# A change to a kernel

A Trainium2 kernel in raw Bass. Each change is traced through the code before it is run; then its result is given, and at the end why.

## The inputs

From the reference program:

~~~python
kernel_name = 'mk_dlrm_tower_d1_rec_r8_8f3510'
~~~

The reference program's inputs, by name, type and shape:

~~~text
dense_ctx: float32 [1024, 16]
ids: int32 [1024, 32]
tbl_0: float32 [1000, 32]
tbl_1: float32 [125000, 32]
tbl_2: float32 [125000, 32]
tbl_3: float32 [12500, 32]
tbl_4: float32 [12500, 32]
tbl_5: float32 [1000, 32]
tbl_6: float32 [1000, 32]
tbl_7: float32 [1250, 32]
tbl_8: float32 [12500, 32]
tbl_9: float32 [12500, 32]
tbl_10: float32 [12500, 32]
tbl_11: float32 [1000, 32]
tbl_12: float32 [12500, 32]
tbl_13: float32 [1000, 32]
tbl_14: float32 [1000, 32]
tbl_15: float32 [12500, 32]
tbl_16: float32 [125000, 32]
tbl_17: float32 [1250, 32]
tbl_18: float32 [125000, 32]
tbl_19: float32 [1250, 32]
tbl_20: float32 [1250, 32]
tbl_21: float32 [12500, 32]
tbl_22: float32 [1000, 32]
tbl_23: float32 [12500, 32]
tbl_24: float32 [1000, 32]
tbl_25: float32 [1250, 32]
tbl_26: float32 [125000, 32]
tbl_27: float32 [1000, 32]
tbl_28: float32 [125000, 32]
tbl_29: float32 [1250, 32]
tbl_30: float32 [1250, 32]
tbl_31: float32 [1250, 32]
W_top1: float32 [272, 512]
b_top1: float32 [512]
W_top2: float32 [512, 256]
b_top2: float32 [256]
W_top3: float32 [256, 1]
L0_rec_filter_0: float32 [1, 1024, 128]
L0_rec_filter_1: float32 [1, 4096, 128]
~~~

## The kernel

This version passes the check below. Lines that stand in the diff are not repeated here, as marked.

~~~python
from contextlib import ExitStack
import numpy as np
import concourse.bass as bass
from concourse import mybir
ALU = mybir.AluOpType
ACT = mybir.ActivationFunctionType
AX = mybir.AxisListType
F32 = mybir.dt.float32
F32R = mybir.dt.float32r
I32 = mybir.dt.int32
P = 128
B, F, D, N = 1024, 32, 32, 128
GROUPS = B // P
CPG = 8
DPC = D // CPG
COLS = DPC * P
CHUNKS = GROUPS * CPG
# ... lines 18 to 32 stand in the diff
    if s < HEAD:
        return s + PER - HEAD
    k, j = divmod(s - HEAD, PER)
    return j + 2 if k == LAST else j
def decode(s):
    j = place(s)
# ... lines 39 to 89 stand in the diff
        zsum = sb("zsum", [P, 2, B])
        wt1_sb = sb("wt1_sb", [P, 2, H1])
        wt1d_sb = sb("wt1d_sb", [DENSE, H1])
        wt2_sb = sb("wt2_sb", [P, H1 // P, H2])
        wt3_sb = sb("wt3_sb", [P, H2 // P])
        bt1_sb = sb("bt1_sb", [P, H1 // P])
# ... lines 96 to 110 stand in the diff
        y_sb = ring[0:1, 6 * 512:8 * 512]
        ids_in, f1_in, f0_in, const_in, tower_in = (
# ... lines 113 to 141 stand in the diff
            sp.dma_start(wt3_sb[:], wt3).then_inc(tower_in, 16)
# ... lines 143 to 148 stand in the diff
        @block.gpsimd
        def _(pool):
            def load_ids(g):
                nc.gpsimd.tensor_copy(ids_now[:], ids_sb[:, g, :] if isinstance(g, int)
                                      else ids_sb[:, bass.ds(g, 1), :].rearrange("p a f -> p (a f)")
                                      ).then_inc(ids_ready, 1)
                pool.wait_ge(ids_ready, g + 1)
            def gather(f):
# ... lines 157 to 188 stand in the diff
                        gather(f)
            pool.wait_ge(ids_in, 16)
# ... lines 191 to 225 stand in the diff
            def store_e4(c):
                act.wait_ge(e4_spread, c + 1)
                nc.scalar.activation(e4[:], misc[:], ACT.Copy).then_inc(e4_ready, 1)
            def round_16(c):
                act.wait_ge(p16_ready, c + 1)
# ... lines 231 to 280 stand in the diff
            relu_c0(0, 0)
            for s in range(2, HEAD):
                round_step(s, static)
                if s == 3:
                    store_est(1, 1)
                if s == 5:
                    store_e4(1)
            with act.Fori(0, (CHUNKS - 2) // 2) as i:
                iteration(0, i)
# ... lines 290 to 302 stand in the diff
                    if half:
                        act.wait_ge(y_sum, 1)
                    nc.scalar.activation(h2[:, m], acc1[:, m], ACT.Relu,
                                         bias=bt2_sb[:, m:m + 1]).then_inc(h2_ready, 1)
                act.wait_ge(y_sum, half + 1)
                nc.scalar.activation(y_sb[:, 512 * half:512 * (half + 1)], acc0[0:1, :],
                                     ACT.Copy).then_inc(y_ready, 1)
        @block.vector
        def _(dve):
            def product(s, n):
                layer, c, item = decode(s)
# ... lines 314 to 339 stand in the diff
                    dve.wait_ge(x16_ready, c)
                nc.vector.tensor_tensor(p16[:], misc[:], e4[:], ALU.mult).then_inc(p16_ready, 1)
            def lo_16(c):
                dve.wait_ge(x16_hi, c + 1)
                nc.vector.tensor_tensor(x16[F:2 * F], p16[F:2 * F], x16[F:2 * F].bitcast(F32),
                                        ALU.subtract).then_inc(x16_ready, 1)
            def zslice(layer, g):
# ... lines 347 to 356 stand in the diff
                z = zslice(1, g)
                nc.vector.scalar_tensor_tensor(out=z, in0=acc1[:, parity], scalar=0.0, in1=z,
                                               op0=ALU.max, op1=ALU.add).then_inc(z1_added, 1)
            def iteration(k, base=None):
# ... lines 361 to 382 stand in the diff
            dve.wait_ge(split_hi, 1)
            nc.vector.tensor_tensor(f16[2 * F:3 * F], w0a_raw[2 * F:3 * F, 4, :],
                                    f16[2 * F:3 * F].bitcast(F32), ALU.subtract).then_inc(split_lo, 1)
            nc.vector.memset(f16[3 * F:4 * F].bitcast(F32), 0.0).then_inc(split_lo, 1)
            dve.wait_ge(split_hi, 2)
            nc.vector.tensor_tensor(f0l[:], w0a_raw[:, 0:4, :], f0h[:].bitcast(F32),
                                    ALU.subtract).then_inc(split_lo, 1)
            dve.wait_ge(split_hi, 3)
            nc.vector.tensor_tensor(f1l[:], w1_raw, f1h[:].bitcast(F32),
                                    ALU.subtract).then_inc(split_lo, 1)
            dve.wait_ge(consts_ready, 2)
# ... lines 394 to 410 stand in the diff
                iteration(1, i)
# ... lines 412 to 419 stand in the diff
            for half in range(2):
                for layer in range(2):
                    gs = slice(half * GROUPS // 2, (half + 1) * GROUPS // 2)
                    nc.vector.tensor_reduce(
                        zsum[:, layer, 512 * half:512 * (half + 1)].rearrange("p (g b) -> p g b", b=P),
                        zacc[:, layer, gs, :].rearrange("p g (d b) -> p g b d", b=P),
                        AX.X, ALU.add).then_inc(z_ready, 1)
        @block.tensor
# ... lines 428 to 464 stand in the diff
                pe.matmul(acc0[:], f16[:], x16[:], start=False, stop=True).then_inc(acc0_done, 1)
            def turn(c):
                pe.wait_ge(staged, c + 1)
# ... lines 468 to 474 stand in the diff
                pe.wait_ge(est_ready, c + 1)
                pe.matmul(misc[:], shift[:, 5], est[:, parity], start=True,
                          stop=True).then_inc(e4_spread, 1)
# ... lines 478 to 484 stand in the diff
                    products(s, n)
# ... lines 486 to 503 stand in the diff
            products(1, static)
            products_16(0)
            for s in range(2, 2 + AHEAD):
                spread_step(s, static)
            for s in range(2, HEAD):
                if s == 3:
                    turn(1)
                if s == 5:
                    spread_e4(1, 1)
                spread_step(s + AHEAD, static)
                products(s, static)
            with pe.Fori(0, (CHUNKS - 2) // 2) as i:
                iteration(0, i)
# ... lines 517 to 523 stand in the diff
                for m in range(H1 // P):
# ... lines 525 to 531 stand in the diff
                              stop=True).then_inc(h1_sum, 1)
                for m in range(H2 // P):
                    if half:
                        pe.wait_ge(h2_ready, m + 1)
                    for t in range(H1 // P):
                        if m == 0:
                            pe.wait_ge(h1_ready, 4 * half + t + 1)
                        mm = pe.matmul(acc1[:, m], wt2_sb[:, t, m * P:(m + 1) * P], h1[:, t],
                                       start=(t == 0), stop=(t == H1 // P - 1))
                    mm.then_inc(h2_sum, 1)
                if half:
                    pe.wait_ge(y_ready, 1)
                for t in range(H2 // P):
                    pe.wait_ge(h2_ready, 2 * half + t + 1)
                    mm = pe.matmul(acc0[0:1, :], wt3_sb[:, t:t + 1], h2[:, t],
# ... lines 547 to 562 stand in the diff
    from concourse.bass_utils import run_bass_kernel_spmd
    x = {k: np.asarray(v) for k, v in inputs.items()}
    f0 = x["L0_rec_filter_0"][0].reshape(F, F, N)
    f = np.arange(F)
    w0a = np.zeros((P, 5, N), np.float32)
    w0b = np.zeros((P, 4, N), np.float32)
    for s in range(16):
        r = slice((s % 4) * F, (s % 4 + 1) * F)
        w0a[r, s // 4] = f0[f, (f + s) % F]
        if s:
# ... lines 573 to 579 stand in the diff
        "dense_t": np.ascontiguousarray(x["dense_ctx"].T),
        "wt1": x["W_top1"][:2 * N], "wt1d": x["W_top1"][2 * N:], "wt2": x["W_top2"],
        "wt3": np.ascontiguousarray(x["W_top3"].reshape(H2 // P, P).T),
        "bt1": np.ascontiguousarray(x["b_top1"].reshape(H1 // P, P).T),
        "bt2": np.ascontiguousarray(x["b_top2"].reshape(H2 // P, P).T),
    }
    arrays = {f"in_{k}": np.ascontiguousarray(v) for k, v in arrays.items()}
    nc = bacc.Bacc("TRN2", target_bir_lowering=False, num_devices=1)
    ap = {k: nc.dram_tensor(k, v.shape, mybir.dt.from_np(v.dtype), kind="ExternalInput").ap()
          for k, v in arrays.items()}
    out = nc.dram_tensor("out", (B,), F32, kind="ExternalOutput").ap()
    build(nc, [ap[f"in_tbl_{i}"] for i in range(F)], ap["in_ids"], ap["in_w0a"], ap["in_w0b"],
          ap["in_w1"], ap["in_consts"], ap["in_dense_t"], ap["in_wt1"], ap["in_wt1d"], ap["in_wt2"],
          ap["in_wt3"], ap["in_bt1"], ap["in_bt2"], out)
    r = run_bass_kernel_spmd(nc, [arrays], core_ids=[0])
    return r.results[0]["out"].reshape(B, 1)
~~~

## The check

Each version is built for the chip and then run in the instruction-level simulator with its race detector on. The run must end, and the outputs must be finite and agree with the reference within bounds. A version can fail by a data race, a semaphore race, a deadlock, NaN or inf, wrong values, a read of memory that it has not written, or a refusal by the build. The simulator fills memory that was never written with NaN and refuses most reads of bytes that still belong to an earlier tile.

## Change 1, to the kernel above

~~~diff
--- before.py
+++ after.py
@@ -18,15 +18,18 @@
 LAST = CHUNKS - 1
 TILES0 = 4
 DENSE, H1, H2 = 16, 512, 256
-PAIRS = F // 2
-HALF = PAIRS // 2
+HPT, MPT = 4, 32
+HG, MG = F // HPT, N // MPT
+PAIRS = HG * MG // 2
+EARLY, LATE = 4, 12
 PER = 2 + PAIRS
-HEAD = 2 + HALF
+HEAD = 2 + EARLY
 STEPS = CHUNKS * PER
 AHEAD = 4
 DELTA = 2
-SPREADS, PRODS, HIS, LOS = 2, 4, 6, 4
-DVE_SUBS = (1, 4, 6, 9, 12, 14, 17)
+BANKS, PRODS, HIS, LOS = 4, 6, 4, 4
+POOL, DVE, FULL = range(3)
+KIND = [{"P": POOL, "D": DVE, "F": FULL}[x] for x in "PDPFPFPDFPPFPDFPFP"]
 def place(s):
     if s < 2:
         return s
@@ -39,51 +42,73 @@
     k = -1 if s < HEAD else (s - HEAD) // PER
     if j < 2:
         return 0, k + 1, j
-    if j < 2 + HALF:
-        return 1, k, j - 2 + HALF
-    return 1, k + 1, j - 2 - HALF
-def on_dve(s):
-    return place(s) in DVE_SUBS
-DVE_PER = len(DVE_SUBS)
-POOL_PER = PER - DVE_PER
-DVE_BEFORE = [0]
+    if j < 2 + LATE:
+        return 1, k, j - 2 + EARLY
+    return 1, k + 1, j - 2 - LATE
+def kind(s):
+    return KIND[place(s)]
+BEFORE = [[0, 0, 0]]
 for _s in range(STEPS):
-    DVE_BEFORE.append(DVE_BEFORE[-1] + on_dve(_s))
-def dve_before(s):
-    return DVE_BEFORE[s]
-def pool_before(s):
-    return s - DVE_BEFORE[s]
+    BEFORE.append([c + (kind(_s) == x) for x, c in enumerate(BEFORE[-1])])
+RATE = [KIND.count(x) for x in range(3)]
+SPLIT_RATE = RATE[POOL] + RATE[DVE]
+def before(s, x):
+    return BEFORE[s][x]
+def split_before(s):
+    return BEFORE[s][POOL] + BEFORE[s][DVE]
+def split_step(i):
+    s = i
+    while split_before(s + 1) <= i:
+        s += 1
+    return s
+BANK, FREED = [], []
+_last, _n = {}, 0
+for _s in range(STEPS):
+    _layer, _, _item = decode(_s)
+    _w = 2 if _layer == 0 else 1
+    if _layer == 1 and _item % 2:
+        BANK.append(BANK[-1])
+        FREED.append(None)
+    else:
+        BANK.append(_n % BANKS)
+        FREED.append(max((_last.get((_n + x) % BANKS, -1) for x in range(_w))))
+        _n += _w
+    for _x in range(_w):
+        _last[BANK[-1] + _x] = _s
 def last_step(chunk):
-    return HEAD + PER * chunk + (1 if chunk < LAST else -1) + HALF
+    return HEAD + PER * chunk + (1 if chunk < LAST else -1) + LATE
+FULL_ITEMS = [(j - 2 + EARLY if j < 2 + LATE else j - 2 - LATE) for j in range(2, PER) if KIND[j] == FULL]
 def build(nc, tables, ids, w0a, w0b, w1, consts, dense_t, wt1, wt1d, wt2, wt3, bt1, bt2, out):
     with ExitStack() as ctx:
         def sb(name, shape, dt=F32):
             return ctx.enter_context(nc.sbuf_tensor(name, shape, dt))
         def sem(name):
             return ctx.enter_context(nc.semaphore(name))
-        spread = ctx.enter_context(nc.psum_tensor("spread", [P, SPREADS, 2, COLS], F32))
+        espread = ctx.enter_context(nc.psum_tensor("espread", [P, BANKS, COLS], F32))
         acc1 = ctx.enter_context(nc.psum_tensor("acc1", [P, 2, COLS], F32))
         acc0 = ctx.enter_context(nc.psum_tensor("acc0", [P, COLS], F32))
         misc = ctx.enter_context(nc.psum_tensor("misc", [P, COLS], F32))
         prod = sb("prod", [P, PRODS, 2, COLS])
         hi = sb("hi", [P, HIS, 2, COLS], F32R)
         lo = sb("lo", [P, LOS, 2, COLS], F32R)
-        f1h = sb("f1h", [P, F, N], F32R)
-        f1l = sb("f1l", [P, F, N], F32R)
+        f1h = sb("f1h", [P, HG * MG, N], F32R)
+        f1l = sb("f1l", [P, HG * MG, N], F32R)
+        f1 = sb("f1", [P, len(FULL_ITEMS), 2, N])
         f0h = sb("f0h", [P, TILES0, N], F32R)
         f0l = sb("f0l", [P, TILES0, N], F32R)
         f16 = sb("f16", [P, N], F32R)
-        pick = sb("pick", [P, F, P], F32R)
+        pick = sb("pick", [P, HG, P], F32R)
         shift = sb("shift", [P, 6, P], F32R)
         ident = sb("ident", [P, P])
         ids_sb = sb("ids_sb", [P, GROUPS, F], I32)
         ids_now = sb("ids_now", [P, F], I32)
         rows = sb("rows", [P, F, D])
-        emb = sb("emb", [P, 2 * CPG, DPC, 2 * F], F32R)
-        stage = sb("stage", [P, DPC, 2, 2 * F])
+        emb = sb("emb", [P, 2, F, D])
+        stage = sb("stage", [P, DPC, 4, F], F32R)
         est = sb("est", [P, 2, COLS], F32R)
         e4 = sb("e4", [P, COLS])
-        c0 = sb("c0", [P, 2, COLS])
+        c0 = sb("c0", [P, COLS])
+        cspread = sb("cspread", [P, 2, MG, COLS])
         p16 = sb("p16", [P, COLS])
         x16 = sb("x16", [P, COLS], F32R)
         zacc = sb("zacc", [P, 2, GROUPS, COLS])
@@ -96,15 +121,15 @@
         bt2_sb = sb("bt2_sb", [P, H2 // P])
         dense_sb = sb("dense_sb", [DENSE, B])
         raw = zacc[:].rearrange("p a g c -> p (a g c)")
-        w1_raw = raw[:, 0:F * N].rearrange("p (h n) -> p h n", n=N)
+        w1_raw = raw[:, 0:HG * MG * N].rearrange("p (t n) -> p t n", n=N)
         at = F * N
         w0a_raw = raw[:, at:at + 5 * N].rearrange("p (t n) -> p t n", n=N)
         at += 5 * N
         w0b_raw = raw[:, at:at + 4 * N].rearrange("p (t n) -> p t n", n=N)
         at += 4 * N
-        pick_raw = raw[:, at:at + F]
-        at += F
-        shift_raw = raw[:, at:at + 6 * P].rearrange("p (t n) -> p t n", n=P)
+        const_raw = raw[:, at:at + (HG + 6) * P]
+        pick_raw = const_raw[:, 0:HG * P].rearrange("p (t n) -> p t n", n=P)
+        shift_raw = const_raw[:, HG * P:].rearrange("p (t n) -> p t n", n=P)
         ring = prod[:].rearrange("p a b c -> p (a b c)")
         h1 = ring[:, 0:4 * 512].rearrange("p (m c) -> p m c", c=512)
         h2 = ring[:, 4 * 512:6 * 512].rearrange("p (m c) -> p m c", c=512)
@@ -113,29 +138,38 @@
             sem(x) for x in ("ids_in", "f1_in", "f0_in", "const_in", "tower_in"))
         split_hi, f0_sum, split_lo, consts_ready, cleared = (
             sem(x) for x in ("split_hi", "f0_sum", "split_lo", "consts_ready", "cleared"))
-        ids_ready, gathered, emb_hi, emb_ready = (
-            sem(x) for x in ("ids_ready", "gathered", "emb_hi", "emb_ready"))
-        staged, turned, est_ready, e4_spread, e4_ready = (
-            sem(x) for x in ("staged", "turned", "est_ready", "e4_spread", "e4_ready"))
+        ids_ready, gathered, emb_ready = (sem(x) for x in ("ids_ready", "gathered", "emb_ready"))
+        stage_zero, stage_hi, staged, turned, est_ready, e4_spread, e4_ready = (
+            sem(x) for x in ("stage_zero", "stage_hi", "staged", "turned", "est_ready", "e4_spread", "e4_ready"))
         spread_ready, prod_ready, hi_ready, lo_pool, lo_dve, step_done = (
             sem(x) for x in ("spread_ready", "prod_ready", "hi_ready", "lo_pool", "lo_dve", "step_done"))
         s16_spread, p16_ready, x16_hi, x16_ready, acc0_done, c0_ready = (
             sem(x) for x in ("s16_spread", "p16_ready", "x16_hi", "x16_ready", "acc0_done", "c0_ready"))
+        cspread_in = [sem("cspread_in_even"), sem("cspread_in_odd")]
         z0_added, z1_added, z_ready = (sem(x) for x in ("z0_added", "z1_added", "z_ready"))
         h1_sum, h1_ready, h2_sum, h2_ready, y_sum, y_ready, stored = (
             sem(x) for x in ("h1_sum", "h1_ready", "h2_sum", "h2_ready", "y_sum", "y_ready", "stored"))
+        CSPREAD = 16 * MG * HPT
+        TOWER_IN = 16 * (len(FULL_ITEMS) + 7)
         def two(ap):
             return ap.unsqueeze(1).to_broadcast([P, 2, COLS])
+        def emb_chunk(c):
+            g = c // CPG
+            if isinstance(c, int):
+                return emb[:, g % 2, :, c % CPG * DPC:(c % CPG + 1) * DPC].rearrange("p f d -> p d f")
+            return emb[:, bass.ds(g % 2, 1), :, bass.ds((c % CPG) * DPC, DPC)].rearrange(
+                "p a f d -> p d (a f)")
         block = ctx.enter_context(nc.Block())
         @block.sync
         def _(sp):
             sp.dma_start(ids_sb[:], ids.rearrange("(g p) f -> p g f", p=P)).then_inc(ids_in, 16)
-            sp.dma_start(raw[:, F * N + 9 * N:F * N + 9 * N + F + 6 * P],
-                         consts[:, 0:F + 6 * P]).then_inc(const_in, 16)
-            sp.dma_start(ident[:], consts[:, F + 6 * P:]).then_inc(const_in, 16)
+            sp.dma_start(const_raw, consts[:, 0:(HG + 6) * P]).then_inc(const_in, 16)
+            sp.dma_start(ident[:], consts[:, (HG + 6) * P:]).then_inc(const_in, 16)
             sp.dma_start(w0a_raw, w0a).then_inc(f0_in, 16)
             sp.dma_start(w0b_raw, w0b).then_inc(f0_in, 16)
             sp.dma_start(w1_raw, w1).then_inc(f1_in, 16)
+            for i, item in enumerate(FULL_ITEMS):
+                sp.dma_start(f1[:, i], w1[:, 2 * item:2 * item + 2]).then_inc(tower_in, 16)
             sp.dma_start(wt1_sb[:], wt1.rearrange("(t p) n -> p t n", p=P)).then_inc(tower_in, 16)
             sp.dma_start(wt1d_sb[:], wt1d).then_inc(tower_in, 16)
             sp.dma_start(wt2_sb[:], wt2.rearrange("(t p) n -> p t n", p=P)).then_inc(tower_in, 16)
@@ -143,6 +177,19 @@
             sp.dma_start(bt1_sb[:], bt1).then_inc(tower_in, 16)
             sp.dma_start(bt2_sb[:], bt2).then_inc(tower_in, 16)
             sp.dma_start(dense_sb[:], dense_t).then_inc(tower_in, 16)
+            def spread_c0(c, parity, used):
+                sp.wait_ge(c0_ready, c + 1)
+                if used is not None:
+                    sp.wait_ge(prod_ready, used)
+                for mg in range(MG):
+                    for r in range(HPT):
+                        sp.dma_start(cspread[MPT * r:MPT * (r + 1), parity, mg, :],
+                                     c0[MPT * mg:MPT * (mg + 1), :]).then_inc(cspread_in[parity], 16)
+            spread_c0(0, 0, None)
+            spread_c0(1, 1, None)
+            with sp.Fori(0, (CHUNKS - 2) // 2) as i:
+                for c in (2, 3):
+                    spread_c0(i * 2 + c, c % 2, i * (2 * PER) + last_step(c - 2) + 1)
             sp.wait_ge(y_ready, 2)
             sp.dma_start(out.unsqueeze(0), y_sb).then_inc(stored, 16)
             sp.wait_ge(stored, 16)
@@ -157,32 +204,25 @@
                 nc.gpsimd.indirect_dma_start(
                     rows[:, f, :], None, tables[f],
                     bass.IndirectOffsetOnAxis(ap=ids_now[:, f:f + 1], axis=0)).then_inc(gathered, 16)
-            def split_rows(g, parity, first=False):
+            def keep_rows(g, parity):
                 pool.wait_ge(gathered, (g + 1) * (16 * F))
-                if not first:
+                if not (isinstance(g, int) and g < 2):
                     pool.wait_ge(staged, (g - 1) * CPG)
-                src = rows[:].rearrange("p f d -> p d f")
-                if isinstance(parity, int):
-                    half = emb[:, CPG * parity:CPG * (parity + 1), :, :]
-                else:
-                    half = emb[:, bass.ds(parity * CPG, CPG), :, :]
-                half = half.rearrange("p c d x -> p (c d) x")
-                nc.gpsimd.tensor_copy(half[:, :, 0:F], src).then_inc(emb_hi, 1)
-                pool.wait_ge(emb_hi, g + 1)
-                nc.gpsimd.tensor_tensor(half[:, :, F:2 * F], src, half[:, :, 0:F].bitcast(F32),
-                                        ALU.subtract).then_inc(emb_ready, 1)
-                pool.wait_ge(emb_ready, g + 1)
+                half = emb[:, parity] if isinstance(parity, int) else \
+                    emb[:, bass.ds(parity, 1)].rearrange("p a f d -> p (a f) d")
+                nc.gpsimd.dma_start(half, rows[:]).then_inc(emb_ready, 16)
             def sub(s, base=None, per=0):
                 def n(rate, const):
                     return const if base is None else base * (rate * per) + const
-                pool.wait_ge(hi_ready, n(PER, s + 1))
-                if s >= LOS:
-                    pool.wait_ge(step_done, n(PER, s + 1 - LOS))
-                nc.gpsimd.tensor_tensor(lo[:, s % LOS], prod[:, s % PRODS],
-                                        hi[:, s % HIS].bitcast(F32), ALU.subtract).then_inc(lo_pool, 1)
+                i = split_before(s)
+                pool.wait_ge(hi_ready, n(SPLIT_RATE, i + 1))
+                if i >= LOS:
+                    pool.wait_ge(step_done, n(PER, split_step(i - LOS) + 1))
+                nc.gpsimd.tensor_tensor(lo[:, i % LOS], prod[:, s % PRODS],
+                                        hi[:, i % HIS].bitcast(F32), ALU.subtract).then_inc(lo_pool, 1)
             def iteration(k, fields, base=None, per=0):
-                js = range(HALF if k == LAST else PER)
-                mine = [s for s in (HEAD + k * PER + j for j in js) if not on_dve(s)]
+                js = range(LATE if k == LAST else PER)
+                mine = [s for s in (HEAD + k * PER + j for j in js) if kind(s) == POOL]
                 for i, s in enumerate(mine):
                     sub(s, base, per)
                     for f in fields[len(fields) * i // len(mine):len(fields) * (i + 1) // len(mine)]:
@@ -191,35 +231,33 @@
             load_ids(0)
             for f in range(F):
                 gather(f)
-            split_rows(0, 0, first=True)
+            keep_rows(0, 0)
+            pool.wait_ge(emb_ready, 16)
             load_ids(1)
             for s in range(HEAD):
-                if not on_dve(s):
+                if kind(s) == POOL:
                     sub(s)
-            for k in range(6):
-                iteration(k, range(6 * k, min(6 * k + 6, F)))
-            split_rows(1, 1, first=True)
+            for k in range(5):
+                iteration(k, range(F * k // 5, F * (k + 1) // 5))
+            keep_rows(1, 1)
+            iteration(5, range(0))
             with pool.Fori(0, GROUPS - 2) as i:
+                pool.wait_ge(emb_ready, i * 16 + 32)
                 load_ids(i + 2)
                 for m in range(CPG):
-                    fields = range(5 * m, min(5 * m + 5, F))
-                    iteration(6 + m, fields, i, CPG)
-                split_rows(i + 2, i % 2)
+                    iteration(6 + m, range(F * m // 7, F * (m + 1) // 7) if m < 7 else range(0), i, CPG)
+                    if m == 6:
+                        keep_rows(i + 2, i % 2)
             for k in range(6 + CPG * (GROUPS - 2), CHUNKS):
                 iteration(k, range(0))
         @block.scalar
         def _(act):
-            def stage_chunk(c, ring_at, group):
-                act.wait_ge(emb_ready, group + 1)
-                if not (isinstance(c, int) and c == 0):
+            def stage_chunk(c):
+                static = isinstance(c, int)
+                act.wait_ge(emb_ready, (c // CPG + 1) * 16)
+                if not (static and c == 0):
                     act.wait_ge(turned, c)
-                src = emb[:].bitcast(F32).rearrange("p a d x -> p (a d x)")
-                size = DPC * 2 * F
-                src = (src[:, bass.ds(ring_at * size, size)] if not isinstance(ring_at, int)
-                       else src[:, ring_at * size:(ring_at + 1) * size])
-                src = src.rearrange("p (d x) -> p d x", d=DPC)
-                nc.scalar.activation(stage[:], src.unsqueeze(2).to_broadcast([P, DPC, 2, 2 * F]),
-                                     ACT.Copy).then_inc(staged, 1)
+                nc.scalar.activation(stage[:, :, 0, :], emb_chunk(c), ACT.Copy).then_inc(stage_hi, 1)
             def store_est(c, parity):
                 act.wait_ge(turned, c + 1)
                 nc.scalar.activation(est[:, parity], misc[:], ACT.Copy).then_inc(est_ready, 1)
@@ -231,50 +269,52 @@
                 if not (isinstance(c, int) and c == 0):
                     act.wait_ge(acc0_done, c)
                 nc.scalar.activation(x16[:], p16[:], ACT.Copy).then_inc(x16_hi, 1)
-            def relu_c0(c, parity, used=None):
+            def relu_c0(c, parity):
                 act.wait_ge(acc0_done, c + 1)
-                if used is not None:
-                    act.wait_ge(prod_ready, used)
-                nc.scalar.activation(c0[:, parity], acc0[:], ACT.Relu).then_inc(c0_ready, 1)
+                if not (isinstance(c, int) and c == 0):
+                    act.wait_ge(z0_added, c + 1)
+                    act.wait_ge(cspread_in[1 - parity], ((c - 1) // 2 + 1) * (16 * MG * HPT))
+                nc.scalar.activation(c0[:], acc0[:], ACT.Relu).then_inc(c0_ready, 1)
             def round_step(s, n):
+                if kind(s) == FULL:
+                    return
+                i = split_before(s)
                 act.wait_ge(prod_ready, n(PER, s + 1))
-                if s >= HIS:
-                    act.wait_ge(step_done, n(PER, s + 1 - HIS))
-                nc.scalar.activation(hi[:, s % HIS], prod[:, s % PRODS], ACT.Copy).then_inc(hi_ready, 1)
+                if i >= HIS:
+                    act.wait_ge(step_done, n(PER, split_step(i - HIS) + 1))
+                nc.scalar.activation(hi[:, i % HIS], prod[:, s % PRODS], ACT.Copy).then_inc(hi_ready, 1)
             def iteration(k, base=None):
                 def n(rate, const):
                     return const if base is None else base * (rate * 2) + const
-                for j in range(HALF if k == LAST else PER):
+                for j in range(LATE if k == LAST else PER):
                     s = HEAD + k * PER + j
                     round_step(s, n)
                     j = place(s)
                     if j == 2 and k < LAST:
                         round_16(n(1, k + 1))
-                    if j == 5 and k + 2 < CHUNKS:
-                        c = n(1, k + 2)
-                        stage_chunk(c, c % (2 * CPG), c // CPG)
+                    if j == 7 and k + 2 < CHUNKS:
+                        stage_chunk(n(1, k + 2))
                     if j == 6 and k < LAST:
-                        relu_c0(n(1, k + 1), (k + 1) % 2, n(PER, last_step(k - 1) + 1))
-                    if j == 9 and k + 2 < CHUNKS:
+                        relu_c0(n(1, k + 1), (k + 1) % 2)
+                    if j == 12 and k + 2 < CHUNKS:
                         store_est(n(1, k + 2), k % 2)
-                    if j == 12 and k + 2 < CHUNKS:
+                    if j == 15 and k + 2 < CHUNKS:
                         store_e4(n(1, k + 2))
             def static(rate, const):
                 return const
             act.wait_ge(const_in, 32)
             nc.scalar.activation(shift[:], shift_raw, ACT.Copy).then_inc(consts_ready, 1)
-            nc.scalar.activation(pick[:], pick_raw.unsqueeze(2).to_broadcast([P, F, P]),
-                                 ACT.Copy).then_inc(consts_ready, 1)
+            nc.scalar.activation(pick[:], pick_raw, ACT.Copy).then_inc(consts_ready, 1)
             act.wait_ge(f0_in, 32)
             nc.scalar.activation(f16[:], w0a_raw[:, 4, :], ACT.Copy).then_inc(split_hi, 1)
             act.wait_ge(f0_sum, 1)
             nc.scalar.activation(f0h[:], w0a_raw[:, 0:4, :], ACT.Copy).then_inc(split_hi, 1)
             act.wait_ge(f1_in, 16)
             nc.scalar.activation(f1h[:], w1_raw, ACT.Copy).then_inc(split_hi, 1)
-            stage_chunk(0, 0, 0)
+            stage_chunk(0)
             store_est(0, 0)
             store_e4(0)
-            stage_chunk(1, 1, 0)
+            stage_chunk(1)
             round_step(0, static)
             round_step(1, static)
             round_16(0)
@@ -290,13 +330,13 @@
                 iteration(1, i)
             iteration(LAST - 1)
             iteration(LAST)
-            act.wait_ge(tower_in, 16 * 7)
+            act.wait_ge(tower_in, TOWER_IN)
             for half in range(2):
                 for m in range(H1 // P):
                     act.wait_ge(h1_sum, 4 * half + m + 1)
                     if half:
                         act.wait_ge(h2_sum, 2)
-                    nc.scalar.activation(h1[:, m], spread[:, m // 2, m % 2], ACT.Relu,
+                    nc.scalar.activation(h1[:, m], espread[:, m], ACT.Relu,
                                          bias=bt1_sb[:, m:m + 1]).then_inc(h1_ready, 1)
                 for m in range(H2 // P):
                     act.wait_ge(h2_sum, 2 * half + m + 1)
@@ -314,26 +354,33 @@
                 dve.wait_ge(spread_ready, n(PER, s + 1))
                 if s >= PRODS:
                     old = s - PRODS
-                    if on_dve(old):
-                        dve.wait_ge(lo_dve, n(DVE_PER, dve_before(old) + 1))
-                    else:
-                        dve.wait_ge(lo_pool, n(POOL_PER, pool_before(old) + 1))
+                    used, rate = {POOL: (lo_pool, RATE[POOL]), DVE: (lo_dve, RATE[DVE]),
+                                  FULL: (step_done, PER)}[kind(old)]
+                    count = old if kind(old) == FULL else before(old, kind(old))
+                    dve.wait_ge(used, n(rate, count + 1))
                 if layer == 0:
                     if item == 0:
                         dve.wait_ge(e4_ready, n(1, c + 1))
-                    other = e4[:]
+                    a, b = espread[:, BANK[s]:BANK[s] + 2], two(e4[:])
                 else:
                     if item == 0:
-                        dve.wait_ge(c0_ready, n(1, c + 1))
-                    other = c0[:, c % 2]
-                nc.vector.tensor_tensor(prod[:, s % PRODS], spread[:, s % SPREADS], two(other),
-                                        ALU.mult).then_inc(prod_ready, 1)
+                        dve.wait_ge(cspread_in[c % 2], n(CSPREAD // 2, CSPREAD * (c // 2 + 1)))
+                    mg = 2 * (item % 2)
+                    a, b = two(espread[:, BANK[s]]), cspread[:, c % 2, mg:mg + 2]
+                nc.vector.tensor_tensor(prod[:, s % PRODS], a, b, ALU.mult).then_inc(prod_ready, 1)
             def sub(s, n):
-                dve.wait_ge(hi_ready, n(PER, s + 1))
-                if s >= LOS:
-                    dve.wait_ge(step_done, n(PER, s + 1 - LOS))
-                nc.vector.tensor_tensor(lo[:, s % LOS], prod[:, s % PRODS],
-                                        hi[:, s % HIS].bitcast(F32), ALU.subtract).then_inc(lo_dve, 1)
+                if kind(s) != DVE:
+                    return
+                i = split_before(s)
+                dve.wait_ge(hi_ready, n(SPLIT_RATE, i + 1))
+                if i >= LOS:
+                    dve.wait_ge(step_done, n(PER, split_step(i - LOS) + 1))
+                nc.vector.tensor_tensor(lo[:, i % LOS], prod[:, s % PRODS],
+                                        hi[:, i % HIS].bitcast(F32), ALU.subtract).then_inc(lo_dve, 1)
+            def stage_lo(c):
+                dve.wait_ge(stage_hi, c + 1)
+                nc.vector.tensor_tensor(stage[:, :, 1, :], emb_chunk(c), stage[:, :, 0, :].bitcast(F32),
+                                        ALU.subtract).then_inc(staged, 1)
             def product_16(c):
                 dve.wait_ge(s16_spread, c + 1)
                 if not (isinstance(c, int) and c == 0):
@@ -347,10 +394,11 @@
                 if isinstance(g, int):
                     return zacc[:, layer, g, :]
                 return zacc[:, layer, bass.ds(g, 1), :].rearrange("p a c -> p (a c)")
-            def add_z0(c, parity, g):
+            def add_z0(c, g):
+                dve.wait_ge(c0_ready, c + 1)
                 dve.wait_ge(z0_added, c + 1)
                 z = zslice(0, g)
-                nc.vector.tensor_tensor(z, c0[:, parity], z, ALU.add).then_inc(z0_added, 1)
+                nc.vector.tensor_tensor(z, c0[:], z, ALU.add).then_inc(z0_added, 1)
             def add_z1(c, parity, g, done):
                 dve.wait_ge(step_done, done)
                 dve.wait_ge(z1_added, c + 1)
@@ -361,22 +409,24 @@
                 def n(rate, const):
                     return const if base is None else base * (rate * 2) + const
                 c = n(1, k)
-                for j in range(HALF if k == LAST else PER):
+                for j in range(LATE if k == LAST else PER):
                     s = HEAD + k * PER + j
                     product(s, n)
-                    if on_dve(s - DELTA):
-                        sub(s - DELTA, n)
+                    sub(s - DELTA, n)
                     j = place(s)
                     if j == 2 and k < LAST:
                         product_16(n(1, k + 1))
                     if j == 4 and k < LAST:
                         lo_16(n(1, k + 1))
-                    if j == 7:
-                        add_z0(c, k % 2, c // CPG)
-                    if j == 15:
+                    if j == 9 and k < LAST:
+                        add_z0(n(1, k + 1), n(1, k + 1) // CPG)
+                    if j == 11 and k + 2 < CHUNKS:
+                        stage_lo(n(1, k + 2))
+                    if j == 17:
                         add_z1(c, k % 2, c // CPG, n(PER, last_step(k) + 1))
             def static(rate, const):
                 return const
+            nc.vector.memset(stage[:, :, 2:4, :].bitcast(F32), 0.0).then_inc(stage_zero, 1)
             dve.wait_ge(f0_in, 32)
             nc.vector.tensor_tensor(w0a_raw[:, 0:4, :], w0a_raw[:, 0:4, :], w0b_raw,
                                     ALU.add).then_inc(f0_sum, 1)
@@ -394,17 +444,18 @@
             dve.wait_ge(split_lo, 4)
             nc.vector.memset(zacc[:, 0], 0.0).then_inc(z0_added, 1)
             nc.vector.memset(zacc[:, 1], 0.0).then_inc(z1_added, 1)
+            stage_lo(0)
             product(0, static)
             product(1, static)
             product_16(0)
-            if on_dve(0):
-                sub(0, static)
-            if on_dve(1):
-                sub(1, static)
+            sub(0, static)
+            sub(1, static)
             lo_16(0)
+            add_z0(0, 0)
+            stage_lo(1)
             for s in range(2, HEAD):
                 product(s, static)
-                if s - DELTA >= 2 and on_dve(s - DELTA):
+                if s - DELTA >= 2:
                     sub(s - DELTA, static)
             with dve.Fori(0, (CHUNKS - 2) // 2) as i:
                 iteration(0, i)
@@ -412,8 +463,7 @@
             iteration(LAST - 1)
             iteration(LAST)
             for s in range(STEPS - DELTA, STEPS):
-                if on_dve(s):
-                    sub(s, static)
+                sub(s, static)
             add_z1(LAST, LAST % 2, GROUPS - 1, STEPS)
             dve.wait_ge(z0_added, CHUNKS + 1)
             dve.wait_ge(z1_added, CHUNKS + 1)
@@ -428,37 +478,49 @@
         def _(pe):
             def spread_step(s, n):
                 layer, c, item = decode(s)
-                if s >= SPREADS:
-                    pe.wait_ge(prod_ready, n(PER, s + 1 - SPREADS))
+                if FREED[s] is None:
+                    return
+                if FREED[s] >= 0:
+                    pe.wait_ge(prod_ready, n(PER, FREED[s] + 1))
                 if layer == 0 and item == 0:
                     pe.wait_ge(est_ready, n(1, c + 1))
-                for i in range(2):
-                    lhs = shift[:, 2 * item + i] if layer == 0 else pick[:, 2 * item + i]
-                    mm = pe.matmul(spread[:, s % SPREADS, i], lhs, est[:, c % 2], start=True, stop=True)
-                mm.then_inc(spread_ready, 1)
+                if layer == 0:
+                    pe.matmul(espread[:, BANK[s]], shift[:, 2 * item], est[:, c % 2],
+                              start=True, stop=True)
+                    pe.matmul(espread[:, BANK[s] + 1], shift[:, 2 * item + 1], est[:, c % 2],
+                              start=True, stop=True).then_inc(spread_ready, 1)
+                else:
+                    pe.matmul(espread[:, BANK[s]], pick[:, item // 2], est[:, c % 2],
+                              start=True, stop=True).then_inc(spread_ready, 2)
                 if layer == 0 and item == 1:
                     pe.wait_ge(e4_ready, n(1, c + 1))
                     pe.matmul(misc[:], shift[:, 4], est[:, c % 2], start=True,
                               stop=True).then_inc(s16_spread, 1)
             def products(s, n):
                 layer, c, item = decode(s)
-                if on_dve(s):
-                    pe.wait_ge(lo_dve, n(DVE_PER, dve_before(s) + 1))
+                x = kind(s)
+                if x == FULL:
+                    pe.wait_ge(prod_ready, n(PER, s + 1))
                 else:
-                    pe.wait_ge(lo_pool, n(POOL_PER, pool_before(s) + 1))
+                    pe.wait_ge(lo_dve if x == DVE else lo_pool, n(RATE[x], before(s, x) + 1))
                 if layer == 0 and item == 0 and not (s < HEAD):
                     pe.wait_ge(c0_ready, n(1, c))
                 if layer == 1 and item == 0 and not (s < HEAD):
                     pe.wait_ge(z1_added, n(1, c))
                 wh, wl = (f0h, f0l) if layer == 0 else (f1h, f1l)
                 acc = acc0[:] if layer == 0 else acc1[:, c % 2]
+                q = split_before(s)
                 for i in range(2):
                     w = 2 * item + i
-                    h, l = hi[:, s % HIS, i], lo[:, s % LOS, i]
+                    stop = layer == 1 and w == HG * MG - 1
+                    if x == FULL:
+                        mm = pe.matmul(acc, f1[:, FULL_ITEMS.index(item), i], prod[:, s % PRODS, i],
+                                       start=(w == 0), stop=stop)
+                        continue
+                    h, l = hi[:, q % HIS, i], lo[:, q % LOS, i]
                     pe.matmul(acc, wl[:, w], h, start=(w == 0), stop=False)
                     pe.matmul(acc, wh[:, w], l, start=False, stop=False)
-                    mm = pe.matmul(acc, wh[:, w], h, start=False,
-                                   stop=(layer == 1 and w == F - 1))
+                    mm = pe.matmul(acc, wh[:, w], h, start=False, stop=stop)
                 mm.then_inc(step_done, 1)
             def products_16(c):
                 pe.wait_ge(x16_ready, c + 1)
@@ -468,7 +530,7 @@
                 if not (isinstance(c, int) and c == 0):
                     pe.wait_ge(p16_ready, c)
                 for d in range(DPC):
-                    src = stage[:, d].rearrange("p r x -> p (r x)")
+                    src = stage[:, d].bitcast(F32).rearrange("p r x -> p (r x)")
                     t = pe.transpose(misc[:, d * P:(d + 1) * P], src, ident[:])
                 t.then_inc(turned, 1)
             def spread_e4(c, parity):
@@ -478,7 +540,7 @@
             def iteration(k, base=None):
                 def n(rate, const):
                     return const if base is None else base * (rate * 2) + const
-                for j in range(HALF if k == LAST else PER):
+                for j in range(LATE if k == LAST else PER):
                     s = HEAD + k * PER + j
                     if s + AHEAD < STEPS:
                         spread_step(s + AHEAD, n)
@@ -486,18 +548,20 @@
                     j = place(s)
                     if j == 2 and k < LAST:
                         products_16(n(1, k + 1))
-                    if j == 5 and k + 2 < CHUNKS:
+                    if j == 8 and k + 2 < CHUNKS:
                         turn(n(1, k + 2))
-                    if j == 8 and k + 2 < CHUNKS:
+                    if j == 11 and k + 2 < CHUNKS:
                         spread_e4(n(1, k + 2), k % 2)
             def static(rate, const):
                 return const
             pe.wait_ge(const_in, 32)
             pe.wait_ge(consts_ready, 2)
+            pe.wait_ge(stage_zero, 1)
             turn(0)
             spread_e4(0, 0)
             spread_step(0, static)
             spread_step(1, static)
+            pe.wait_ge(tower_in, TOWER_IN)
             pe.wait_ge(split_hi, 3)
             pe.wait_ge(split_lo, 4)
             products(0, static)
@@ -517,7 +581,7 @@
                 iteration(1, i)
             iteration(LAST - 1)
             iteration(LAST)
-            pe.wait_ge(tower_in, 16 * 7)
+            pe.wait_ge(tower_in, TOWER_IN)
             for half in range(2):
                 cols = slice(512 * half, 512 * (half + 1))
                 pe.wait_ge(z_ready, 2 * half + 2)
@@ -525,7 +589,7 @@
                     ms = slice(m * P, (m + 1) * P)
                     if half:
                         pe.wait_ge(h1_ready, m + 1)
-                    o = spread[:, m // 2, m % 2]
+                    o = espread[:, m]
                     pe.matmul(o, wt1_sb[:, 0, ms], zsum[:, 0, cols], start=True, stop=False)
                     pe.matmul(o, wt1_sb[:, 1, ms], zsum[:, 1, cols], start=False, stop=False)
                     pe.matmul(o, wt1d_sb[:, ms], dense_sb[:, cols], start=False,
@@ -547,16 +611,14 @@
                                    start=(t == 0), stop=(t == H2 // P - 1))
                 mm.then_inc(y_sum, 1)
 def layout_constants():
-    k = np.arange(P)
-    out = np.zeros((P, F + 7 * P), np.float32)
-    half = k < 2 * F
-    out[:, :F] = (k[:, None] % F == np.arange(F)[None, :]) & half[:, None]
-    col = np.arange(P)
-    for t in range(6):
-        s = 4 * t + col // F if t < 4 else np.full(P, 16 if t == 4 else 0)
-        src = (col % F + s) % F
-        out[:, F + t * P:F + (t + 1) * P] = (k[:, None] % F == src[None, :]) & half[:, None]
-    out[:, F + 6 * P:] = np.eye(P)
+    k, col = np.arange(P), np.arange(P)
+    takes = [HPT * hg + col // MPT for hg in range(HG)]
+    takes += [(col % F + 4 * t + col // F) % F for t in range(TILES0)]
+    takes += [(col % F + 16) % F, col % F]
+    out = np.zeros((P, (HG + 7) * P), np.float32)
+    for t, f in enumerate(takes):
+        out[:, t * P:(t + 1) * P] = (k[:, None] % F == f[None, :]) & (k[:, None] < 2 * F)
+    out[:, (HG + 6) * P:] = np.eye(P)
     return out
 def kernel(**inputs):
     import concourse.bacc as bacc
@@ -573,7 +635,8 @@
             w0b[r, s // 4] = f0[(f + s) % F, f]
     for r in range(4):
         w0a[r * F:(r + 1) * F, 4] = f0[f, (f + 16) % F]
-    w1 = np.ascontiguousarray(x["L0_rec_filter_1"][0].reshape(F, N, N).transpose(1, 0, 2))
+    w1 = x["L0_rec_filter_1"][0].reshape(HG, HPT, MG, MPT, N).transpose(1, 3, 0, 2, 4)
+    w1 = w1.reshape(P, HG * MG, N)
     arrays = {f"tbl_{i}": x[f"tbl_{i}"] for i in range(F)}
     arrays |= {
         "ids": x["ids"], "w0a": w0a, "w0b": w0b, "w1": w1, "consts": layout_constants(),
~~~

### Trace

1. The diff, in its order.
- Constants: PAIRS=16, PER=18, HEAD goes from 10 to 6, LATE=12. BANKS=4, PRODS=6, HIS=LOS=4, and the KIND table is new.
- decode, the counters BEFORE/split_step, and the BANK/FREED tables.
- Buffers: espread (4 banks), f1, pick, emb, stage, c0, cspread.
- Raw views, semaphores (stage_zero, stage_hi, cspread_in) and emb_chunk.
- SP: f1 loads and spread_c0.
- Pool: keep_rows, sub and the gather spacing.
- ACT: stage_chunk, relu_c0, round_step and moved places.
- DVE: product, sub, stage_lo, add_z0.
- PE: spread_step, products, turn and moved places.
- Host: layout_constants and the w1 order.

2. Periods. KIND has P at 0,2,4,6,9,10,12,15,17, D at 1,7,13 and F at 3,5,8,11,14,16. The counts are 9, 3 and 6, so SPLIT_RATE=12. 12%4=0 and 18%6=0, so the slots repeat per chunk. STEPS=64*18=1152, and HEAD+63*18+12 is also 1152. The counts agree.

3. Banks. espread 4, acc1 2, acc0 1 and misc 1 make 8 banks. s=0 takes 0,1; s=1 takes 2,3; s=2,3 share 0; s=4,5 share 1; s=6 takes 2,3; s=7 takes 0,1. A period adds 2*2+8=12 to `_n`, so a layer 0 pair always starts at 2 or 0 and never runs past bank 3. s=24 takes 2,3 again. FREED[10]=6 and FREED[28]=24, which is periodic. Could an overwrite beat a read? `pe.wait_ge(prod_ready, n(PER, FREED[s] + 1))` covers the last reader of each bank.

4. Space. In bytes per partition: prod 24576, hi/lo/f1h/f1l 65536, f1 6144, f0h/f0l/f16 4608, pick/shift/ident 7680, ids 1152, rows 4096, emb 8192, stage 2048, est 4096, e4/c0 4096, cspread 16384, p16/x16 4096, zacc 32768, zsum 8192, wt1/wt1d/wt2 10240, dense 4096, small vectors 32. The sum is 208032 against 212992 (the roughly 208 KiB that the Trainium skill's SBUF page leaves usable), so it fits. The raw views use 4096+1152+1792=7040 of 8192 elements. y_sb ends at 4096 of the ring's 6144.

5. Layer 1 arithmetic. w=2*item+i gives hg=item//2 and mg=2*(item%2)+i. product uses `mg = 2 * (item % 2)` and PE uses `pick[:, item // 2]`. The w1 transpose puts (HPT, MPT) on partitions, and cspread partition 32r+m holds c0[32*mg+m]. These match.

6. cspread and c0. SP waits on prod_ready 20 for chunk 2 (last_step(0)=19), so the old copy has been read. relu_c0(c) waits z0_added c+1 and the full 256 per chunk on the other parity. Can two chunks in flight fill one count? relu_c0(c+1) waits for chunk c's spread, so chunk c+2's DMAs cannot overlap it. That is what the DMA page of the Trainium skill requires: only the full count means landed.

7. emb and rows. keep_rows(g) waits for all gathers, and for g>=2 on staged (g-1)*8. load_ids(1) follows emb_ready 16, and the loop waits i*16+32. Rows are not overwritten early. stage thirds and quarters are zeroed before `pe.wait_ge(stage_zero, 1)`.

8. PE in the start-up. The head changed from 10 to 6, while the head loop itself is unchanged text:
`for s in range(2, HEAD):` / `if s == 3: turn(1)` / `if s == 5: spread_e4(1, 1)` / `spread_step(s + AHEAD, static)`.
With AHEAD=4 the trip s=2 calls spread_step(6). Which step is that? place(6): 6>=HEAD, divmod(0,18)=(0,0), place 0. decode gives k=0 and returns (0, 1, 0): layer 0, chunk 1, item 0. FREED[6]=1, so it is not None, and prod_ready 2 is reachable. Next comes `if layer == 0 and item == 0: pe.wait_ge(est_ready, n(1, c + 1))`, a wait for est_ready 2.

9. Who raises est_ready to 2? ACT's `store_est(0, 0)` gives 1. The second is `store_est(1, 1)` at s==3 of ACT's head loop. It begins with `act.wait_ge(turned, c + 1)`, turned 2. turned is incremented only by the last transpose of turn. turn(0) gives 1, and turn(1) stands in PE's trip s=3, behind the blocked wait of trip s=2 in the same queue. No other engine increments turned. ACT waits on PE and PE waits on ACT, with no alternative source.

10. Could an omitted line call turn(1) earlier? From `products(1, static)` through the head loop the PE text is printed. Before it, the diff prints turn(0), spread_e4(0, 0), spread_step(0), spread_step(1) and products(0), with only waits between. With the old HEAD=10 the first chunk 1 step was 10, spread in trip s=6, after both turn(1) and spread_e4(1, 1). The new HEAD moves it ahead of them.

11. The next trip has the same shape. s=3 calls spread_step(7), layer 0 item 1, which waits e4_ready 2, while spread_e4(1, 1) stands in trip s=5. So even past turn(1) the queue would stop again.

12. Does anything earlier fail? PE reaches trip s=2 after products(0), products(1) and products_16(0). Those need split_hi 3, split_lo 4, tower_in, lo_pool 1 (step 0 is P), lo_dve 1 (step 1 is D, `sub(1, static)`) and x16_ready. Each has its producer ahead: DVE does stage_lo(0), the products, sub(1), lo_16(0). stage_lo(1) needs stage_hi 2, and ACT issues stage_chunk(1) once turned is 1. spread_step(2) to (5) need prod_ready 1 only. No earlier stop or unordered access appears.

13. Steady state, briefly. turn(k+2) at place 8 waits for DVE's stage_lo at place 11, whose product needs slot place 5 (step_done) and a spread issued at place 6. It can proceed. The trouble is confined to the head.

14. Weighing. The space, bank and count checks close. The wait of step 8 is certain on every schedule: PE stands on est_ready 2 while ACT stands on turned 2. The forecast is a hang in the start-up, before the first loop.

Verdict before the run: it deadlocks (chance of passing: 3 in 100).

### Result

The version deadlocked.

~~~text
DeadlockException: Deadlock detected!
simulate(): machine quiescent with 21 timeline(s) still parked — deadlock:
  Core 0: PE waits for ACT, ACT waits for PE.
  The program has branches, so an instruction said to be still to come may never run.
  Core 0: PE is stuck at I-2407 (Matmult, kernel.py:488): est_ready (Sem117) is 1 and must be >= 2. ACT I-1472 (Activation, kernel.py:263) would add 1, but ACT is stuck at it; 2 more instructions would add to it.
  Core 0: ACT is stuck at I-1472 (Activation, kernel.py:263): turned (Sem116) is 1 and must be >=
~~~

## Trying a fix

Steps 8 to 10 found this. PE at est_ready 1 of 2 is spread_step(6) in trip s=2; ACT at turned 1 is store_est(1, 1), whose bound the message cuts off. Step 11's e4_ready wait is the same slip, so spread_e4(1, 1) must move ahead too.

~~~diff
--- before.py
+++ after.py
@@ -570,9 +570,7 @@
             for s in range(2, 2 + AHEAD):
                 spread_step(s, static)
+            turn(1)
+            spread_e4(1, 1)
             for s in range(2, HEAD):
-                if s == 3:
-                    turn(1)
-                if s == 5:
-                    spread_e4(1, 1)
                 spread_step(s + AHEAD, static)
                 products(s, static)
~~~

turn(1) needs staged 2 and p16_ready 1, both reachable after products_16(0). spread_e4(1, 1) needs est_ready 2: ACT first needs prod_ready 4, which spreads 2 to 5, already queued, allow. store_e4(1) then follows prod_ready 6, before any new step_done. No buffer or count changes, and misc keeps its guards. The remaining risk is a second fault in the steady loops or the values, hidden until now by the early stop. Chance of passing: 85 in 100.

The patched version passed the check.

The run confirms that the two moved calls together break the start-up cycle and that the later loops finish with right values; the patched version was not run on a chip. It cures the fault. ACT's head loop needs no change. Neither move was tested alone.

## Why change 1 failed

The rule comes from the code and the message: an increment later in a queue cannot satisfy an earlier wait in it, nor can one on another engine that waits for that later increment. Before the change, step 10 was the first of chunk 1 and was spread in trip s=6, after both calls. A chip would hang too, as these are the program's own waits.

The trace in hindsight. Steps 8 and 9 decided it, and they hold. The recounts of FREED[6]=1, FREED[10]=6, 1152 steps, 208032 bytes and 256 per cspread chunk hold as well.

Step 12, that nothing stops earlier, is settled for PE and ACT by where the message finds them. Step 11's second stop is real by the code but was not reached; the patched version removes it as well. Step 13's view that the steady state proceeds is borne out by the patched version, which leaves those loops as they were. Step 10 rested on printed context, not on left-out lines.

To carry over. When a change shortens a pipeline's prologue but keeps its lookahead, recompute which chunk each prologue lookahead reaches, and check that every increment it waits for stands earlier in the same queue or on an engine not waiting behind it.
